# A change to a kernel

A Trainium2 kernel in raw Bass. Each change is traced through the code before it is run; then its result is given, and at the end why.

## The inputs

From the reference program:

~~~python
kernel_name = 'mk_vit_tower_d2_tok_img768_r4_2d0731'
~~~

The reference program's inputs, by name, type and shape:

~~~text
x: float32 [64, 3, 112, 112]
L0_tok_ln1_g: float32 [768]
L0_tok_ln1_b: float32 [768]
L0_tok_W: float32 [768, 192]
L0_tok_b: float32 [192]
L0_tok_ln2_g: float32 [192]
L0_tok_ln2_b: float32 [192]
L0_attn_W_qkv: float32 [192, 576]
L0_attn_b_qkv: float32 [576]
L0_attn_W_proj: float32 [192, 192]
L0_attn_b_proj: float32 [192]
L0_attn_W_gp: float32 [192, 49]
L0_attn_alpha: float32 [1]
L0_ffn_f_know: float32 [128, 192, 128]
L0_ffn_r_know: float32 [128, 128, 192]
L0_ffn_W_fk: float32 [192, 64]
L0_ffn_b_fk: float32 [64]
L0_ffn_W_rk: float32 [192, 64]
L0_ffn_b_rk: float32 [64]
L0_ffn_emb_fk: float32 [128, 64]
L0_ffn_emb_rk: float32 [128, 64]
L1_attn_qkv_w: float32 [576, 192]
L1_attn_qkv_b: float32 [576]
L1_attn_proj_w: float32 [192, 192]
L1_attn_proj_b: float32 [192]
L1_attn_temperature: float32 [1]
L1_ffn_switch_w: float32 [192, 8]
L1_ffn_switch_b: float32 [8]
L1_ffn_w1: float32 [8, 192, 768]
L1_ffn_b1: float32 [8, 768]
L1_ffn_w2: float32 [8, 768, 192]
L1_ffn_b2: float32 [8, 192]
~~~

## The kernel

This version passes the check below. Parts that the changes do not touch are left out, as marked.

~~~python
from contextlib import ExitStack
import concourse.bass as bass
from concourse import mybir
ALU = mybir.AluOpType
ACT = mybir.ActivationFunctionType
AX = mybir.AxisListType
F32 = mybir.dt.float32
I32 = mybir.dt.int32
U32 = mybir.dt.uint32
P = 128
IMAGES = 64
SEQ = 49
TOKENS = IMAGES * SEQ
TILES = -(-TOKENS // P)
PADDED = TILES * P
LAST = TOKENS - (TILES - 1) * P
GROUP = 5
TURNS = TILES // GROUP
D = 192
DH = D // 2
# ... lines 21 to 23 left out
SLOT = 64
# ... lines 25 to 29 left out
EXPERT_SLOTS = -(-CAPACITY // P) * P
# ... lines 31 to 38 left out
X_CHUNKS = 3
SLOT_TILES = -(-(4 * PADDED // P + NEURONS - 1) // NT_RING) * NT_RING
class Program:
    def __init__(self, nc, ctx):
        self.nc, self.ctx = nc, ctx
        self.of_stage, self.cleared = [], []
        self.software = {name: [nc.alloc_semaphore(f"{name}{i}") for i in range(n)] for name, n in (
            ("scatter0_sent", 1), ("nt0_stored", X_CHUNKS), ("comb0_gathered", GROUP), ("comb0_sent", 1),
            ("nt1_stored", X_CHUNKS), ("comb1_gathered", GROUP), ("comb1_sent", 1), ("moe_sent", 1), ("ex_stored", 2),
            ("fin_gathered", GROUP))}
    def sb(self, name, shape, dt=F32):
        return self.ctx.enter_context(self.nc.sbuf_tensor(name, shape, dt))
    def bank(self, name):
        return self.ctx.enter_context(self.nc.psum_tensor(name, [P, 512], F32))
    def lasting(self, name):
        return self.nc.alloc_semaphore(name)
    def sem(self, name):
        self.of_stage.append(self.nc.alloc_semaphore(name))
        return self.of_stage[-1]
    def stage(self, build, *args):
        self.of_stage = []
        build(self.nc, self, *args)
        for sem in self.cleared:
            self.nc.release_semaphore(sem)
        for sem in self.of_stage:
            self.nc.gpsimd.sem_clear(sem)
        self.cleared = self.of_stage
def row_to_all(dram_row, n, parts=P):
    return dram_row.rearrange("(a n) -> a n", a=1).broadcast_to([parts, n])
def load_constants(nc, p, m, a):
    s = m.sems
# ... lines 70 to 72 left out
    with nc.Block() as block:
        @block.sync
        def _(sp):
            for g in range(TURNS):
                t0 = g * GROUP
                n = GROUP if g < TURNS - 1 else GROUP - 1
                sp.dma_start(m.x_all[:, t0:t0 + n, :],
                             a["x"][t0 * P:(t0 + n) * P, :].rearrange("(t q) d -> q t d", q=P)).then_inc(s["c_x"][g], 16)
            for half in range(2):
                sp.dma_start(m.x_all[half * LAST:(half + 1) * LAST, TILES - 1, :],
                             a["x"][(TILES - 1) * P:TOKENS, :]).then_inc(s["c_x"][TURNS - 1], 16)
        @block.scalar
        def _(act):
            act.dma_start(m.w_tok[:, :, :], a["L0_tok_W"].rearrange("(c q) d -> q c d", q=P)).then_inc(s["c_tok"], 16)
            act.dma_start(m.g1[:, :], a["L0_tok_ln1_g"]).then_inc(s["c_tok"], 16)
            act.dma_start(m.b1[:, :], a["L0_tok_ln1_b"]).then_inc(s["c_tok"], 16)
            for name, dst in (("L0_tok_b", m.r_btok), ("L0_tok_ln2_g", m.r_g2), ("L0_tok_ln2_b", m.r_b2)):
                act.dma_start(dst[:, :], row_to_all(a[name], D)).then_inc(s["c_rows"], 16)
        @block.gpsimd
        def _(pool):
            pool.memset(m.ident[:, :], 0.0).then_inc(s["c_ident"], 1)
            pool.memset(m.minus_half[:, :], -0.5)
            pool.memset(m.plus_half[:, :], 0.5)
            pool.memset(m.ones[:, :], 1.0)
            pool.memset(m.zeros[:, :], 0.0).then_inc(s["c_ident"], 1)
            pool.wait_ge(s["c_ident"], 2)
            pool.affine_select(out=m.ident[:, :], in_=m.ident[:, :], compare_op=ALU.not_equal, fill=1.0,
                               base=0, pattern=[[-1, P]], channel_multiplier=1).then_inc(s["c_ident"], 1)
def load_later(sp, m, a):
    s = m.sems
    half = lambda w: w.rearrange("(h q) n -> q h n", h=2)
    for dst, src in ((m.w_qkv0[:, :, :], half(a["L0_attn_W_qkv"])), (m.w_gp[:, :, :], half(a["L0_attn_W_gp"])),
# ... lines 105 to 108 left out
        sp.dma_start(dst, src).then_inc(s["c_attn0"], 16)
# ... lines 110 to 127 left out
    for dst, src in ((m.w_qkv1[:, :, :], half(a["L1_attn_qkv_w"])), (m.w_proj1[:, :, :], half(a["L1_attn_proj_w"])),
# ... lines 129 to 132 left out
        sp.dma_start(dst, src).then_inc(s["c_attn1"], 16)
        m.n_attn1 += 16
    sp.wait_ge(s["c_ident"], 2)
    for g in range(TURNS):
        sp.wait_ge(s["c_x"][g], 16 if g < TURNS - 1 else 48)
# ... lines 138 to 147 left out
def rstd_of_variance(pool, m, mv, rstd, now, n, sem, before):
    pool.tensor_scalar(rstd[:, now], mv[:, now, 1], EPS, None, ALU.add).then_inc(sem, 1)
    pool.wait_ge(sem, before + 1)
    pool.tensor_tensor(rstd[:, now], rstd[:, now], m.minus_half[:, 0:n], ALU.pow).then_inc(sem, 1)
    pool.wait_ge(sem, before + 2)
def row_statistics(dve, m, mv, g, rows_ready, part, aggregated, stats, passed):
# ... lines 154 to 163 left out
    dve.tensor_copy(mv[:, tiles(g * GROUP, GROUP), :], m.mv_group[:, :, :]).then_inc(stats, 1)
    dve.wait_ge(stats, g + 1)
def patch_tokens(nc, p, m, a):
    s = m.sems
    folded, bias_ready, stats_part, stats_ready, rstd_step, shift_ready, xn_ready, turned, xt_ready, y_ready, \
        y_biased, y_part, y_stats, aggregated, y_aggregated, passed = [p.sem("tok_" + n) for n in (
            "folded", "bias_ready", "stats_part", "stats_ready", "rstd_step", "shift_ready", "xn_ready", "turned",
            "xt_ready", "y_ready", "y_biased", "y_part", "y_stats", "aggregated", "y_aggregated", "passed")]
    xt = m.xt_patches
    bn = m.bn[:, 0:GROUP * 12].rearrange("q (j n) -> q j n", j=GROUP)
    def xt_ps(j, lo, hi):
        bank = m.bank[2 * (j % 2) + lo // 4]
# ... lines 176 to 178 left out
    with nc.Block() as block:
        @block.sync
        def _(sp):
            load_later(sp, m, a)
        @block.vector
        def _(dve):
# ... lines 185 to 197 left out
            def token_rows(g):
                for j in range(GROUP):
                    dve.wait_ge(y_ready, g * GROUP + j + 1)
                    dve.tensor_tensor(one(m.h[:, tiles(g * GROUP + j), :]), y_ps(j), m.r_btok[:, :],
                                      ALU.add).then_inc(y_biased, 1)
# ... lines 203 to 216 left out
            for g in range(AHEAD, TURNS):
                dve.wait_ge(s["c_x"][g], 16 if g < TURNS - 1 else 48)
# ... lines 219 to 221 left out
            for g in range(TURNS - AHEAD, TURNS):
                token_rows(g)
        @block.gpsimd
        def _(pool):
            for g in range(TURNS):
                now = slice(g * GROUP, (g + 1) * GROUP)
                pool.wait_ge(stats_ready, g + 1)
                rstd_of_variance(pool, m, m.mv, m.rstd, now, GROUP, rstd_step, 2 * g)
                pool.tensor_tensor(m.shift[:, now], m.mv[:, now, 0], m.rstd[:, now], ALU.mult).then_inc(shift_ready, 1)
                pool.wait_ge(shift_ready, 2 * g + 1)
                pool.tensor_scalar(m.shift[:, now], m.shift[:, now], -1.0, None, ALU.mult).then_inc(shift_ready, 1)
        @block.scalar
        def _(act):
            def normalise(g, j):
                act.wait_ge(shift_ready, 2 * g + 2)
                act.activation(m.xn_patches[:, j, :], one(m.x_all[:, tiles(g * GROUP + j), :]), ACT.Identity, bias=m.shift[:, tiles(g * GROUP + j)],
                               scale=m.rstd[:, tiles(g * GROUP + j)]).then_inc(xn_ready, 1)
            def lift(g, j, before):
                act.wait_ge(turned, g * GROUP + j + 1)
                if before is not None:
                    act.wait_ge(y_ready, before + j + 1)
                act.activation(xt[:, j, 0:4 * P], xt_ps(j, 0, 4), ACT.Copy)
                act.activation(xt[:, j, 4 * P:6 * P], xt_ps(j, 4, 6), ACT.Copy).then_inc(xt_ready, 1)
# ... lines 245 to 249 left out
            with act.Fori(0, TURNS - 2) as g:
# ... lines 251 to 253 left out
            for j in range(GROUP):
                lift(TURNS - 1, j, (TURNS - 2) * GROUP)
        @block.tensor
        def _(pe):
# ... lines 258 to 269 left out
            def project(g, j):
                pe.wait_ge(xt_ready, g * GROUP + j + 1)
                pe.wait_ge(y_biased, g * GROUP + j // 4)
                for c in range(PCH):
                    mm = pe.matmul(y_ps(j), xt[:, j, c * P:(c + 1) * P], m.w_tok[:, c, :],
                                   start=(c == 0), stop=(c == PCH - 1))
                mm.then_inc(y_ready, 1)
# ... lines 277 to 279 left out
            with pe.Fori(0, TURNS - 1) as g:
                for j in range(GROUP):
                    turn(g + (j + 1) // GROUP, (j + 1) % GROUP)
                    project(g, j)
            for j in range(GROUP):
                if j + 1 < GROUP:
                    turn(TURNS - 1, j + 1)
                project(TURNS - 1, j)
def token_norm(nc, p, m):
# ... lines 289 to 298 stand in the diff
        def _(dve):
            gamma = m.r_g2[:, :].unsqueeze(1).broadcast_to([P, GROUP, D])
            beta = m.r_b2[:, :].unsqueeze(1).broadcast_to([P, GROUP, D])
            dve.wait_ge(rstd_step, 2)
            def group(g):
                rows = m.h[:, tiles(g * GROUP, GROUP), :]
                for j in range(GROUP):
                    t = tiles(g * GROUP + j)
                    ins = dve.tensor_scalar(one(m.h[:, t, :]), one(m.h[:, t, :]), one(m.mv2[:, t, 0:1]),
                                            m.rstd2[:, t], ALU.subtract, ALU.mult)
                ins.then_inc(centred, 1)
                dve.wait_ge(centred, g + 1)
                dve.tensor_tensor(rows, rows, gamma, ALU.mult).then_inc(scaled, 1)
                dve.wait_ge(scaled, g + 1)
                dve.tensor_tensor(rows, rows, beta, ALU.add).then_inc(shifted, 1)
                row_statistics(dve, m, m.mv, g, (shifted, g + 1), part, aggregated, stats, passed)
            by_groups(dve, group, lambda g: ln.rows(dve, g))
        @block.tensor
# ... lines 317 to 326 stand in the diff
        self.m, self.stats = m, stats
        self.rstd_step, self.xn_ready, self.turned, self.lifted = [p.sem(f"{name}_{n}") for n in (
            "rstd_step", "xn_ready", "turned", "lifted")]
    def rstd(self, pool, g):
        pool.wait_ge(self.stats, g + 1)
        rstd_of_variance(pool, self.m, self.m.mv, self.m.rstd, slice(g * GROUP, (g + 1) * GROUP), GROUP,
                         self.rstd_step, 2 * g)
    def rows(self, dve, g):
# ... lines 335 to 340 left out
    def turn(self, pe, g):
        m, n = self.m, len(self.BANKS)
        for t in range(g * GROUP, (g + 1) * GROUP):
            pe.wait_ge(self.xn_ready, t + 1)
            if t >= n:
                pe.wait_ge(self.lifted, t - n + 1)
            for c in range(2):
                mm = pe.transpose(m.bank[self.BANKS[t % n]][0:DH, c * P:(c + 1) * P], m.xn[:, t, c * DH:(c + 1) * DH],
                                  m.ident[:, :])
            mm.then_inc(self.turned, 1)
    def lift(self, act, g):
        m = self.m
        for t in range(g * GROUP, (g + 1) * GROUP):
            act.wait_ge(self.turned, t + 1)
            act.activation(m.xt[:, :, t * P:(t + 1) * P],
                           m.bank[self.BANKS[t % len(self.BANKS)]][0:DH, 0:2 * P].rearrange("q (c n) -> q c n", c=2),
                           ACT.Copy).then_inc(self.lifted, 1)
def by_groups(eng, make, rows):
    make(0)
    with eng.Fori(0, TURNS - 1) as g:
# ... lines 361 to 407 stand in the diff
    s = m.sems
    names = ("scores_ready", "row_max", "shift_ready", "v_out", "group_exp", "score_exp", "group_sum", "group_weights",
             "groups_turned", "groups_out", "group_ready", "mixed", "sum_inverse", "weights_ready", "weights_turned",
             "weights_out", "heads_ready", "heads_out", "gate", "v_ready")
    (scores_ready, row_max, shift_ready, v_out, group_exp, score_exp, group_sum, group_weights, groups_turned,
     groups_out, group_ready, mixed, sum_inverse, weights_ready, weights_turned, weights_out, heads_ready,
     heads_out, gate, v_ready) = [p.sem("a0_" + n) for n in names]
    SCALE = float(D) ** -0.5
    with ExitStack() as mem:
        sb = lambda n, shape: mem.enter_context(nc.sbuf_tensor("a0_" + n, shape, F32))
# ... lines 418 to 422 left out
        ge = sb("ge", [P, 2, SEQ])
        gw = sb("gw", [P, 2, SEQ])
        gw_t = sb("gw_t", [SEQ, P])
# ... lines 426 to 431 left out
        with nc.Block() as block:
            @block.tensor
            def _(pe):
                def scores(i):
# ... lines 436 to 439 left out
                    for h in range(2):
                        pe.matmul(S[i % 2][:, 0:P], pair_columns(m.qt, h, i), pair_columns(m.kt, h, i),
                                  start=(h == 0), stop=False)
                    pe.matmul(S[i % 2][:, 0:P], m.pair_row[:, :], m.pair_bar[:, :], start=False, stop=True)
                    for h in range(2):
                        mm = pe.matmul(GL[:, 0:SEQ], pair_columns(m.qt, h, i), m.w_gp[:, h, :], start=(h == 0), stop=(h == 1))
                    mm.then_inc(scores_ready, 1)
                def values(i):
                    if i:
                        pe.wait_ge(v_out, i)
                    for h in range(2):
                        mm = pe.matmul(V[:, 0:D], pair_columns(m.xs, h, i), m.w_qkv0[:, h, 2 * D:3 * D],
                                       start=(h == 0), stop=(h == 1))
                    mm.then_inc(v_ready, 1)
                def turn_groups(i):
# ... lines 455 to 457 left out
                    pe.transpose(GT[0:SEQ, 0:P], gw[:, i % 2, :], m.ident[:, :]).then_inc(groups_turned, 1)
# ... lines 459 to 468 left out
                def heads(i):
# ... lines 470 to 472 left out
                    for h in range(2):
                        mm = pe.matmul(O[0:DH, h * P:(h + 1) * P], v[:, i % 2, h * DH:(h + 1) * DH], weights_t[:, :],
                                       start=True, stop=True)
                    mm.then_inc(heads_ready, 1)
                pe.wait_ge(s["c_attn0"], m.n_attn0)
# ... lines 478 to 498 left out
            def _(dve):
                dve.wait_ge(gate, 1)
                dve.tensor_scalar(a_col[:, 1:2], a_col[:, 0:1], 1.0, None, ALU.add).then_inc(gate, 1)
# ... lines 502 to 504 left out
                dve.tensor_scalar(a_col[:, 1:2], a_col[:, 0:1], -1.0, 1.0, ALU.mult, ALU.add).then_inc(gate, 1)
                dve.wait_ge(gate, 4)
                def maxima(i, u, first=False):
                    dve.wait_ge(scores_ready, i + 1)
                    dve.reduce_max(peak[:, u, 0:1], S[u][:, 0:P], AX.X)
                    dve.reduce_max(peak[:, u, 1:2], GL[:, 0:SEQ], AX.X).then_inc(row_max, 1)
# ... lines 511 to 520 left out
                    dve.tensor_tensor(v[:, u, :], V[:, 0:D], m.r_bv0[:, :], ALU.add).then_inc(v_out, 1)
# ... lines 522 to 535 left out
            def _(act):
                act.wait_ge(s["c_attn0"], m.n_attn0)
# ... lines 538 to 544 left out
                def lift_groups(i, u):
                    act.wait_ge(groups_turned, i + 1)
                    act.wait_ge(group_ready, i)
                    act.activation(gw_t[:, :], GT[0:SEQ, 0:P], ACT.Copy).then_inc(groups_out, 1)
                def body(i, u, ahead):
                    act.wait_ge(weights_turned, i + 1)
                    act.wait_ge(heads_ready, i)
                    act.activation(weights_t[:, :], WT[:, 0:P], ACT.Copy).then_inc(weights_out, 1)
# ... lines 553 to 572 left out
def output_projection(nc, p, m, name, w, r_bias):
    ready, with_bias, added, part, aggregated, stats, passed = [p.sem(f"{name}_{n}") for n in (
        "ready", "with_bias", "added", "part", "aggregated", "stats", "passed")]
    ln = LayerNorm(p, m, name, stats)
    with nc.Block() as block:
        @block.tensor
        def _(pe):
            def project(g):
                for t in range(g * GROUP, (g + 1) * GROUP):
                    if t >= GROUP:
                        pe.wait_ge(added, t - GROUP + 1)
                    for h in range(2):
                        mm = pe.matmul(m.bank[t % GROUP][:, 0:D], m.at[:, h, t * P:(t + 1) * P], w[:, h, :],
                                       start=(h == 0), stop=(h == 1))
                    mm.then_inc(ready, 1)
            project(0)
            project(1)
            for g in range(TURNS):
                if g + 2 < TURNS:
                    project(g + 2)
                ln.turn(pe, g)
        @block.gpsimd
        def _(pool):
            with pool.Fori(0, TURNS) as g:
                rows = m.h[:, tiles(g * GROUP, GROUP), :]
                pool.tensor_tensor(rows, rows, r_bias[:, :].unsqueeze(1).broadcast_to([P, GROUP, D]), ALU.add)\
                    .then_inc(with_bias, 1)
            for g in range(TURNS):
                ln.rstd(pool, g)
        @block.scalar
        def _(act):
            for g in range(TURNS):
                ln.lift(act, g)
        @block.vector
        def _(dve):
            def group(g):
                dve.wait_ge(with_bias, g + 1)
                for j in range(GROUP):
                    dve.wait_ge(ready, g * GROUP + j + 1)
                    row = one(m.h[:, tiles(g * GROUP + j), :])
                    dve.tensor_tensor(row, row, m.bank[j][:, 0:D], ALU.add).then_inc(added, 1)
                row_statistics(dve, m, m.mv, g, (added, g * GROUP + GROUP), part, aggregated, stats, passed)
            by_groups(dve, group, lambda g: ln.rows(dve, g))
# ... lines 616 to 620 left out
def embeddings(nc, p, m):
    s = m.sems
    step, pstep, turned = [p.sem("emb_" + n) for n in ("step", "pstep", "turned")]
    norm = m.bn[:, 64:66]
    with nc.Block() as block:
# ... lines 626 to 643 left out
        def _(pool):
            pool.wait_ge(step, 1)
            pool.tensor_tensor(norm, norm, m.plus_half[:, 0:2], ALU.pow).then_inc(pstep, 1)
            pool.wait_ge(pstep, 1)
            pool.tensor_scalar(norm, norm, 1e-8, None, ALU.add).then_inc(pstep, 1)
        @block.tensor
        def _(pe):
            pe.wait_ge(step, 3)
            pe.transpose(m.bank[0][:, 0:P], m.emb[:, :], m.ident[:, :]).then_inc(turned, 1)
def route(nc, p, m):
    (z_ready, z_out, logits_ready, top, index, shifted, exp_done, mark, four_set, hot, hot_turned, hot_out, less, e4, dsum,
     denom, inverse, passed) = [p.sem("route_" + n) for n in (
         "z_ready", "z_out", "logits_ready", "top", "index", "shifted", "exp_done", "mark", "four_set", "hot",
         "hot_turned", "hot_out", "less", "e4", "dsum", "denom", "inverse", "passed")]
    N = PADDED // 8
    with ExitStack() as mem:
# ... lines 660 to 670 left out
        with nc.Block() as block:
# ... lines 672 to 699 left out
            def _(act):
                with act.Fori(0, 4) as c:
                    for b in range(2):
                        act.wait_ge(z_ready, 2 * c + b + 1)
                        act.activation(zt[:, bass.ds((2 * c + b) * N, N)], m.bank[b][:, 0:N], ACT.Identity,
                                       bias=m.b_route[:, :]).then_inc(z_out, 1)
                def tile(g, b):
                    t = 2 * g + b
                    for r in range(2):
                        act.wait_ge(shifted, t + 1)
                        act.wait_ge(exp_done, 4 * g)
                        act.activation(scratch[:, b, r, :], m.bank[2 * b + r][:, 0:P], ACT.Exp,
                                       bias=one(shift[:, tiles(t), r:r + 1]),
                                       accum_out=one(total[:, tiles(t), r:r + 1])).then_inc(exp_done, 1)
                    for r in range(2):
                        act.wait_ge(hot_turned, 2 * t + r + 1)
                        act.activation(m.chosen[r][:, bass.ds(t * P, P)], m.bank[4 + 2 * r + b][:, 0:P],
                                       ACT.Copy).then_inc(hot_out, 1)
# ... lines 718 to 721 left out
            def _(dve):
# ... lines 723 to 754 left out
                dve.scalar_tensor_tensor(sum4[:, :, :], total[:, :, :], 1e-8, sum4[:, :, :], ALU.mult,
                                         ALU.add).then_inc(denom, 1)
# ... lines 757 to 761 left out
def assign_slots(nc, p, m):
    names = ("counted", "masked", "step", "incl_ready", "owner_ready", "turned", "zmax", "slots_out", "w_step", "passed")
    counted, masked, step, incl_ready, owner_ready, turned, zmax, slots_out, w_step, passed = \
        [p.sem("slots_" + n) for n in names]
    with ExitStack() as mem:
# ... lines 767 to 777 left out
        with nc.Block() as block:
            @block.vector
            def _(dve):
# ... lines 781 to 818 left out
                with dve.Fori(0, TURNS) as g:
# ... lines 820 to 827 left out
                    dve.tensor_scalar(now, z8[:, :, 0:4], -1.0, None, ALU.add).then_inc(slots_out, 1)
# ... lines 829 to 848 left out
        def _(pool):
            pool.wait_ge(filled[0], filled[1])
            for t in range(TILES):
                for k in range(4):
                    pool.indirect_dma_start(out=dst, out_offset=bass.IndirectOffsetOnAxis(
                        ap=m.slots[:, t, r, k:k + 1], axis=0), in_=src[:, t, :], in_offset=None).then_inc(sent, 16)
            pool.wait_ge(sent, 16 * 4 * TILES)
def neuron_tiles(nc, p, m, r, slots_in, weights, slots_out, kh, kp, n):
    x_ready = [p.sem(f"nt{r}_x_ready{i}") for i in range(X_CHUNKS)]
    w_ready = [p.sem(f"nt{r}_w_ready{i}") for i in range(NT_RING)]
    turned, xt_out, o_ready, o_out = [p.sem(f"nt{r}_" + n) for n in ("turned", "xt_out", "o_ready", "o_out")]
    stored = p.software[f"nt{r}_stored"]
    K = kh * kp
    TURN = NT_RING
    PER = TURN // X_CHUNKS
# ... lines 864 to 867 left out
    xt = area(kp, TURN * kh * P).rearrange("q (t n) -> q t n", t=TURN)
    o = area(P, TURN * n).rearrange("q (t n) -> q t n", t=TURN)
    chunk = lambda dram, g, c: dram[bass.ds((g * TURN + c * PER) * P, PER * P), :].rearrange("(t q) d -> q t d", q=P)
    def turns(eng, turn):
        turn(0, None)
        with eng.Fori(0, LOOPS - 1) as g:
            turn(g + 1, g * TURN)
    with nc.Block() as block:
        @block.sync
        def _(sp):
            def turn(g, before):
# ... lines 879 to 881 left out
                for j in range(TURN):
                    if j % PER == 0:
                        if before is not None:
                            sp.wait_ge(turned, before + j + PER)
                        sp.dma_start(x[:, j:j + PER, :], chunk(slots_in, g, j // PER)).then_inc(x_ready[j // PER], 16)
                    if before is not None:
                        sp.wait_ge(o_ready, before + j + 1)
                    sp.dma_start(w[:, j, :, :].rearrange("q h n -> q (h n)"), weights[bass.ds(owners[j], 1), :, :].rearrange("e q n -> q (e n)"))\
                        .then_inc(w_ready[j], 16)
            turns(sp, turn)
        @block.gpsimd
        def _(pool):
            with pool.Fori(0, LOOPS) as g:
                for c in range(X_CHUNKS):
                    pool.wait_ge(o_out, g * TURN + (c + 1) * PER)
                    pool.dma_start(chunk(slots_out, g, c), o[:, c * PER:(c + 1) * PER, :]).then_inc(stored[c], 16)
            for c in range(X_CHUNKS):
                pool.wait_ge(stored[c], 16 * LOOPS)
        @block.tensor
        def _(pe):
            AHEAD = 3
            def turn(g, j, first=False):
                pe.wait_ge(x_ready[j // PER], 16 * g + 16)
# ... lines 905 to 909 left out
            def product(g, j, first=False):
# ... lines 911 to 914 left out
                for h in range(kh):
                    mm = pe.matmul(m.bank[4 + j % 4][:, 0:n], xt[:, j, h * P:(h + 1) * P], w[:, j, h, :],
# ... lines 917 to 924 left out
            with pe.Fori(0, LOOPS - 2) as g:
# ... lines 926 to 933 left out
        def _(act):
            def turn(g, before):
                for j in range(TURN):
                    act.wait_ge(turned, g * TURN + j + 1)
                    if before is not None:
                        act.wait_ge(o_ready, before + j + 1)
                    act.activation(xt[:, j, :], m.bank[j % 4][0:kp, 0:kh * P], ACT.Copy).then_inc(xt_out, 1)
            turns(act, turn)
        @block.vector
        def _(dve):
            def turn(g, before):
                for j in range(TURN):
                    if j % PER == 0 and before is not None:
                        dve.wait_ge(stored[j // PER], 16 * g)
                    dve.wait_ge(o_ready, g * TURN + j + 1)
                    dve.tensor_copy(o[:, j, :], m.bank[4 + j % 4][:, 0:n]).then_inc(o_out, 1)
            turns(dve, turn)
def combine(nc, p, m, r, slots_out, n, dst, scatter_to=None, filled=None):
    gathered = p.software[f"comb{r}_gathered"]
# ... lines 953 to 961 stand in the diff
            def scatter(t):
                pool.wait_ge(summed, t + 1)
                for k in range(4):
                    pool.indirect_dma_start(out=scatter_to, out_offset=bass.IndirectOffsetOnAxis(
                        ap=m.slots[:, t, 1, k:k + 1], axis=0), in_=dst[:, t, :], in_offset=None).then_inc(sent, 16)
            if scatter_to is not None:
                pool.wait_ge(filled[0], filled[1])
            for t in range(TILES):
                if t >= GROUP:
                    pool.wait_ge(summed, t - GROUP + 1)
                for k in range(4):
                    pool.indirect_dma_start(out=rows[:, t % GROUP, k, :], out_offset=None, in_=slots_out,
                                            in_offset=bass.IndirectOffsetOnAxis(ap=m.slots[:, t, r, k:k + 1], axis=0))\
                        .then_inc(gathered[t % GROUP], 16)
                if scatter_to is not None and t >= LAG:
                    scatter(t - LAG)
                if ln and t >= GROUP and t % GROUP == GROUP - 1:
                    ln.rstd(pool, t // GROUP - 1)
            if scatter_to is not None:
# ... lines 981 to 983 left out
            if ln:
                ln.rstd(pool, TURNS - 1)
        @block.vector
        def _(dve):
            def group(g):
                for j in range(GROUP):
# ... lines 990 to 992 left out
                    for k in range(4):
                        w = m.w4[:, tiles(t), r, k:k + 1].rearrange("q a k -> q (a k)")
                        if k == 0 and scatter_to is not None:
                            ins = dve.tensor_scalar(out, rows[:, j, k, :], w, None, ALU.mult)
                        else:
                            ins = dve.scalar_tensor_tensor(out, rows[:, j, k, :], w, out, ALU.mult, ALU.add)
                        if k < 3:
                            ins.then_inc(step, 1)
                            dve.wait_ge(step, 3 * t + k + 1)
                        else:
                            ins.then_inc(summed, 1)
# ... lines 1004 to 1009 stand in the diff
                    group(g)
        if ln:
            @block.tensor
# ... lines 1013 to 1022 stand in the diff
    with nc.Block() as block:
        @block.tensor
        def _(pe):
            pe.wait_ge(s["c_attn1"], m.n_attn1)
            for h in range(2):
                mm = pe.matmul(m.bank[0][:, 0:D], m.b_v1[:, h:h + 1].broadcast_to([DH, P]), m.w_proj1[:, h, :],
                               start=(h == 0), stop=(h == 1))
            mm.then_inc(ready, 1)
        @block.vector
        def _(dve):
            dve.wait_ge(s["c_attn1"], m.n_attn1)
            dve.tensor_scalar(m.score_scale[:, :], m.score_scale[:, :], 0.01, None, ALU.max).then_inc(scaled, 1)
            dve.wait_ge(scaled, 1)
            dve.reciprocal(m.score_scale[:, :], m.score_scale[:, :]).then_inc(scaled, 1)
            dve.wait_ge(scaled, 2)
            dve.tensor_scalar(m.score_scale[:, :], m.score_scale[:, :], float(HEAD) ** -0.5, None, ALU.mult)
            dve.wait_ge(ready, 1)
            dve.tensor_tensor(m.r_bproj1[:, :], m.r_bproj1[:, :], m.bank[0][:, 0:D], ALU.add)
def sparse_attention(nc, p, m):
    s = m.sems
# ... lines 1043 to 1045 left out
    (k_blocks, scores_ready, top1, rest1, top2, rest2, top3, shift_ready, mask_ready, exp_ready, kept_ready, v_ready,
     v_blocks, probs_turned, probs_out, heads_ready, inverse_ready, heads_scaled, heads_turned, heads_out,
     cleared, v_cleared, scores_out, passed) = [p.sem("a1_" + n) for n in names]
    NH, HB = HEADS, HEADS // 2
    VC = 2 * HEAD + 2
    KEYS = HB * SEQ
# ... lines 1052 to 1057 left out
    with ExitStack() as mem:
        sb = lambda n, shape, dt=F32: mem.enter_context(nc.sbuf_tensor("a1_" + n, shape, dt))
        kb = sb("kb", [DH, 2, 2, 2, KEYS])
        work = area(P, NH * SEQ).rearrange("q (h k) -> q h k", h=NH)
        ex = [area(P, NH * SEQ).rearrange("q (h k) -> q h k", h=NH) for _ in range(2)]
        sc = [area(P, NH * SEQ).rearrange("q (h k) -> q h k", h=NH) for _ in range(2)]
        mask = [area(P, KEYS).bitcast(mybir.dt.bfloat16).rearrange("q (h k) -> q h k", h=NH) for _ in range(2)]
        kept = [area(P, NH * SLOT).rearrange("q (h k) -> q h k", h=NH), sb("kept", [P, NH, SLOT])]
# ... lines 1066 to 1075 left out
        with nc.Block() as block:
            @block.tensor
            def _(pe):
                def columns(x, c, i, b):
                    return x[:, c, (2 * i + 1 + b) * SLOT:(2 * i + 2 + b) * SLOT]
                def scores(i):
# ... lines 1082 to 1084 left out
                    for c in range(2):
                        for b in range(2):
                            mm = pe.matmul(S[i % 2][c][b * SLOT:(b + 1) * SLOT, 0:KEYS], columns(m.qt, c, i, b),
# ... lines 1088 to 1136 left out
            def _(pool):
# ... lines 1138 to 1150 left out
                def keep(i, u, first=False):
# ... lines 1152 to 1155 left out
                    pool.tensor_tensor(kept[u][:, :, 0:SEQ], ex[u], mask[u], ALU.mult).then_inc(kept_ready, 1)
# ... lines 1157 to 1169 left out
            def _(dve):
                def select(i, u):
                    half = [range(n * HB, (n + 1) * HB) for n in range(2)]
                    def largest(top, x, n, done):
                        for h in half[n]:
                            ins = dve.max(top[:, h, :], x(h))
                        ins.then_inc(done, 1)
                    def without(top, x, n, done):
                        for h in half[n]:
                            ins = dve.match_replace(work[:, h, :], top[:, h, :], x(h), LOWEST)
                        ins.then_inc(done, 1)
# ... lines 1181 to 1228 left out
            def _(act):
                act.activation(vb[:, :, :, :, :].rearrange("q a b j c -> q (a b j c)"),
                               m.zeros[:, 0:1].broadcast_to([P, 4 * HB * VC]), ACT.Copy).then_inc(v_cleared, 1)
# ... lines 1232 to 1293 left out
def route_experts(nc, p, m):
    s = m.sems
    names = ("logits_ready", "step", "less", "exp_ready", "spread", "turned", "rows_out", "enough", "over_ready",
             "valued", "back_turned", "back_out")
    logits_ready, step, less, exp_ready, spread, turned, rows_out, enough, over_ready, valued, back_turned, \
        back_out = [p.sem("moe_" + n) for n in names]
# ... lines 1300 to 1310 left out
    rows, above, level, run = [area(PADDED) for _ in range(4)]
# ... lines 1312 to 1315 left out
    with nc.Block() as block:
# ... lines 1317 to 1337 left out
        def _(act):
            act.wait_ge(less, 1)
            act.activation(probs, probs, ACT.Exp).then_inc(exp_ready, 1)
            for b in range(BANKS):
                n = min(4, TILES - 4 * b) * P
                act.wait_ge(turned, min(4 * b + 4, TILES))
                act.activation(rows[:, 4 * b * P:4 * b * P + n], m.bank[b][:, 0:n], ACT.Copy).then_inc(rows_out, 1)
# ... lines 1345 to 1409 left out
def scatter_to_experts(nc, p, m):
    sent, = p.software["moe_sent"]
    with nc.Block() as block:
        @block.gpsimd
        def _(pool):
            pool.wait_ge(m.sems["c_fill_moe"], 16)
            for t in range(TILES):
                pool.indirect_dma_start(out=m.moe_in, out_offset=bass.IndirectOffsetOnAxis(
                    ap=m.moe_slot[:, t:t + 1], axis=0), in_=m.xn[:, t, :], in_offset=None).then_inc(sent, 16)
            pool.wait_ge(sent, 16 * TILES)
def experts(nc, p, m, a):
    s = m.sems
    x_ready, w_ready = [[p.sem(f"ex_{n}{u}") for u in range(2)] for n in ("x_ready", "w_ready")]
    stored = p.software["ex_stored"]
    bias_ready = p.sem("ex_bias_ready")
    turned, xt_out, h_ready, h_out, o_ready, o_out = [p.sem("ex_" + n) for n in (
# ... lines 1426 to 1434 left out
    xt = area(DH, 2 * 2 * EXPERT_SLOTS).rearrange("q (u h n) -> q u h n", u=2, h=2)
# ... lines 1436 to 1445 left out
    with nc.Block() as block:
        @block.sync
        def _(sp):
            sp.dma_start(r_down, row_to_all(a["L1_ffn_b2"].rearrange("e d -> (e d)"), EXPERTS * D)).then_inc(bias_ready, 16)
            with sp.Fori(0, EXPERTS // 2) as g:
                for u in range(2):
                    e = 2 * g + u
                    sp.wait_ge(turned, 2 * ST * g)
                    sp.dma_start(x[:, u, :, :], slots(m.moe_in, e)).then_inc(x_ready[u], 16)
                    sp.wait_ge(h_ready, 2 * FC * g)
                    sp.dma_start(w1[:, u, :, :], weights_of(w1_dram, e)).then_inc(w_ready[u], 16)
                    sp.wait_ge(o_ready, 2 * ST * g)
                    sp.dma_start(w2[:, u, :, :], weights_of(w2_dram, e)).then_inc(w_ready[u], 16)
        @block.gpsimd
        def _(pool):
            with pool.Fori(0, EXPERTS // 2) as g:
                for u in range(2):
                    pool.wait_ge(o_out, ST * (2 * g + u + 1))
                    pool.dma_start(slots(m.moe_out, 2 * g + u), o[:, u, :, :]).then_inc(stored[u], 16)
            for u in range(2):
                pool.wait_ge(stored[u], 16 * (EXPERTS // 2))
# ... lines 1467 to 1507 left out
        def _(act):
            with act.Fori(0, EXPERTS // 2) as g:
                for u in range(2):
                    e = 2 * g + u
                    act.wait_ge(o_ready, ST * e)
                    for f in range(FC):
                        act.wait_ge(h_ready, FC * e + f + 1)
                        act.activation(hid[:, f, :], m.bank[2 + f % 2][:, :], ACT.Gelu,
                                       bias=m.b_up[:, bass.ds(e, 1), f]).then_inc(h_out, 1)
        @block.vector
        def _(dve):
# ... lines 1519 to 1523 left out
            def rows(g, u):
                dve.wait_ge(stored[u], 16 * g)
                for t in range(ST):
                    dve.wait_ge(o_ready, ST * (2 * g + u) + t + 1)
                    dve.tensor_tensor(o[:, u, t, :], m.bank[4 + t][:, 0:D], r_down[:, bass.ds((2 * g + u) * D, D)],
                                      ALU.add).then_inc(o_out, 1)
# ... lines 1530 to 1538 left out
def finish(nc, p, m, out):
    gathered = p.software["fin_gathered"]
    first, second = [p.sem("fin_" + n) for n in ("first", "second")]
    stored = m.sems["out_stored"]
    rows = m.arena[:, 0:GROUP * D].rearrange("q (j d) -> q j d", j=GROUP)
    with nc.Block() as block:
        @block.gpsimd
        def _(pool):
            for t in range(TILES):
                if t >= GROUP:
                    pool.wait_ge(second, t - GROUP + 1)
                pool.indirect_dma_start(out=rows[:, t % GROUP, :], out_offset=None, in_=m.moe_out,
                                        in_offset=bass.IndirectOffsetOnAxis(ap=m.moe_row[:, t:t + 1], axis=0))\
                    .then_inc(gathered[t % GROUP], 16)
        @block.vector
        def _(dve):
            with dve.Fori(0, TURNS) as g:
                for j in range(GROUP):
                    t = g * GROUP + j
                    h = one(m.h[:, tiles(t), :])
                    dve.scalar_tensor_tensor(h, one(m.xn[:, tiles(t), :]), m.scale_xn[:, tiles(t)], h, ALU.mult,
                                             ALU.add).then_inc(first, 1)
                for j in range(GROUP):
                    t = g * GROUP + j
                    h = one(m.h[:, tiles(t), :])
                    dve.wait_ge(gathered[j], 16 * g + 16)
                    dve.wait_ge(first, g * GROUP + GROUP)
                    dve.scalar_tensor_tensor(h, rows[:, j, :], m.scale_out[:, tiles(t)], h, ALU.mult,
                                             ALU.add).then_inc(second, 1)
        @block.sync
        def _(sp):
            with sp.Fori(0, TURNS - 1) as g:
                sp.wait_ge(second, g * GROUP + GROUP)
                sp.dma_start(out[bass.ds(g * GROUP * P, GROUP * P), :].rearrange("(j q) d -> q j d", q=P),
                             m.h[:, tiles(g * GROUP, GROUP), :]).then_inc(stored, 16)
            sp.wait_ge(second, TILES)
            t0 = (TURNS - 1) * GROUP
            sp.dma_start(out[t0 * P:(TILES - 1) * P, :].rearrange("(j q) d -> q j d", q=P),
                         m.h[:, t0:TILES - 1, :]).then_inc(stored, 16)
            sp.dma_start(out[(TILES - 1) * P:TOKENS, :], m.h[0:LAST, TILES - 1, :]).then_inc(stored, 16)
            sp.wait_ge(stored, 16 * (TURNS + 1))
class Memory:
    def after_hidden(self):
        at = [PADDED]
        def area(parts, n):
            at[0] += n
            assert at[0] <= 6 * COLS
            return self.arena[0:parts, at[0] - n:at[0]]
        return area
def build(nc, a, out):
    with ExitStack() as ctx:
        p = Program(nc, ctx)
        m = Memory()
        m.sems = {}
        m.bank = [p.bank(f"bank{i}") for i in range(8)]
# ... lines 1594 to 1596 left out
        m.xt = p.sb("xt", [DH, 2, PADDED])
# ... lines 1598 to 1613 left out
        m.n_attn0 = 0
        m.qt, m.kt, m.xs = [m.arena[0:DH, i * 2 * COLS:(i + 1) * 2 * COLS].rearrange("q (h n) -> q h n", h=2)
                            for i in range(3)]
        m.at = m.xt
# ... lines 1618 to 1620 left out
        m.w_qkv0 = m.spare[0:DH, :].rearrange("q (h n) -> q h n", h=2)
        m.w_gp = p.sb("w_gp", [DH, 2, SEQ])
        m.w_proj0 = p.sb("w_proj0", [DH, 2, D])
        m.b_qk0 = p.sb("b_qk0", [DH, 4])
# ... lines 1625 to 1628 left out
        m.w_switch = p.sb("w_switch", [DH, 2, EXPERTS])
# ... lines 1630 to 1639 left out
        m.n_attn1 = 0
        m.w_qkv1 = p.sb("w_qkv1", [DH, 2, 3 * D])
        m.w_proj1 = p.sb("w_proj1", [DH, 2, D])
        m.b_qk1 = p.sb("b_qk1", [DH, 4])
        m.b_v1 = p.sb("b_v1", [DH, 2])
        m.r_bproj1 = p.sb("r_bproj1", [P, D])
        m.score_scale = p.sb("score_scale", [P, 1])
        m.head_mask = p.sb("head_mask", [DH, HEADS // 2])
# ... lines 1648 to 1653 left out
        m.w_route = p.sb("w_route", [DH, 2, 2 * R2])
# ... lines 1655 to 1665 left out
        m.hidden = m.arena[:, 0:PADDED].rearrange("q (t n) -> q t n", t=TILES)
        m.fk_in = nc.dram_tensor("fk_in", [SLOT_TILES * P, D], F32).ap()
        m.fk_out = nc.dram_tensor("fk_out", [SLOT_TILES * P, NEURONS], F32).ap()
        m.rk_in = nc.dram_tensor("rk_in", [SLOT_TILES * P, NEURONS], F32).ap()
        m.rk_out = nc.dram_tensor("rk_out", [SLOT_TILES * P, D], F32).ap()
        n = TILES * PATCH
        m.xt_patches = m.arena[:, n:n + GROUP * PATCH].rearrange("q (j d) -> q j d", j=GROUP)
        n += GROUP * PATCH
        m.w_tok = m.arena[:, n:n + PCH * D].rearrange("q (c d) -> q c d", c=PCH)
# ... lines 1675 to 1681 stand in the diff
        p.stage(route, m)
        p.stage(assign_slots, m)
        filled = (m.sems["c_fill"], 32)
        p.stage(scatter_rows, m, 0, m.xn, m.fk_in, filled)
        p.stage(neuron_tiles, m, 0, m.fk_in, a["L0_ffn_f_know"], m.fk_out, 2, DH, NEURONS)
        p.stage(combine, m, 0, m.fk_out, NEURONS, m.hidden, m.rk_in, filled)
# ... lines 1688 to 1694 stand in the diff
        p.stage(scatter_to_experts, m)
        p.stage(experts, m, a)
        p.stage(finish, m, out)
def _layouts(inputs):
    import numpy as np
    a = {n: np.ascontiguousarray(v) for n, v in inputs.items()}
    grid, side = 7, 16
    patches = a["x"].reshape(IMAGES, 3, grid, side, grid, side).transpose(0, 2, 4, 3, 5, 1)
    a["x"] = patches.reshape(TOKENS, PATCH)
    for n in ("L0_tok_ln1_g", "L0_tok_ln1_b"):
        a[n] = a[n].reshape(PCH, P).T
    a["L0_attn_b_qkv_cols"] = a["L0_attn_b_qkv"][:2 * D].reshape(4, DH).T
    a["L1_attn_qkv_w"], a["L1_attn_proj_w"] = a["L1_attn_qkv_w"].T, a["L1_attn_proj_w"].T
    a["L1_attn_qkv_b"] = a["L1_attn_qkv_b"].reshape(6, DH).T
    a["L0_ffn_f_know"] = a["L0_ffn_f_know"].reshape(NEURONS, 2, DH, NEURONS).transpose(0, 2, 1, 3).reshape(NEURONS, DH, 2 * NEURONS)
    a["L1_ffn_b1"] = a["L1_ffn_b1"].reshape(EXPERTS, HIDDEN // P, P).transpose(2, 0, 1)
    q = np.arange(P)
    columns = np.stack([q < SLOT, q >= SLOT])
    a["c_pair_row"] = columns.astype(np.float32)
    a["c_pair_bar"] = np.where(columns & (q % SLOT < SEQ), 0.0, -1e30).astype(np.float32)
    a["c_iota"] = np.arange(2 * P).astype(np.float32)
    a["c_upto"] = np.triu(np.ones((P, P), np.float32))
    a["c_head_mask"] = (np.arange(DH)[:, None] // HEAD == np.arange(HEADS // 2)).astype(np.float32)
# ... lines 1718 to 1723 left out
def kernel(**inputs):
# ... lines 1725 to 1733 left out
    return r.results[0]["out"].reshape(IMAGES, SEQ, D)
~~~

## The check

Each version is built for the chip and then run in the instruction-level simulator with its race detector on. The run must end, and the outputs must be finite and agree with the reference within bounds. A version can fail by a data race, a semaphore race, a deadlock, NaN or inf, wrong values, a read of memory that it has not written, or a refusal by the build. The simulator fills memory that was never written with NaN and refuses most reads of bytes that still belong to an earlier tile.

## Change 1, to the kernel above

~~~diff
--- before.py
+++ after.py
@@ -289,10 +289,12 @@
     rstd_step, centred, scaled, shifted, part, aggregated, stats, passed = [p.sem("tn_" + n) for n in (
         "rstd_step", "centred", "scaled", "shifted", "part", "aggregated", "stats", "passed")]
     ln = LayerNorm(p, m, "n0", stats)
+    qk = Projection(p, m, "qk0", m.w_qkv0, m.b_qk0, (m.sems["c_attn0"], m.n_attn0), ln.lifted)
     with nc.Block() as block:
         @block.gpsimd
         def _(pool):
             rstd_of_variance(pool, m, m.mv2, m.rstd2, slice(0, TILES), TILES, rstd_step, 0)
+            qk.clear_gaps(pool)
             for g in range(TURNS):
                 ln.rstd(pool, g)
         @block.vector
@@ -317,10 +319,14 @@
         def _(pe):
             for g in range(TURNS):
                 ln.turn(pe, g)
+                if g:
+                    qk.project(pe, g - 1)
+            qk.project(pe, TURNS - 1)
         @block.scalar
         def _(act):
             for g in range(TURNS):
                 ln.lift(act, g)
+                qk.take(act, g)
 class LayerNorm:
     BANKS = (5, 6, 7)
     def __init__(self, p, m, name, stats):
@@ -361,47 +367,47 @@
         make(g + 1)
         rows(g)
     rows(TURNS - 1)
-def project_qk(nc, p, m, name, w, bias, weights_loaded):
-    ready, q_out, k_out, x_out = [p.sem(f"{name}_{n}") for n in ("ready", "q_out", "k_out", "x_out")]
+class Projection:
     PER = 8
     N = PER * SEQ
-    def by_image(x, h, c):
-        return x[:, h, bass.ds((c * PER + 1) * SLOT, PER * SLOT)].rearrange("q (i k) -> q i k", k=SLOT)[:, :, 0:SEQ]
-    with nc.Block() as block:
-        @block.tensor
-        def _(pe):
-            pe.wait_ge(*weights_loaded)
-            with pe.Fori(0, IMAGES // PER) as c:
-                for o in range(4):
-                    pe.wait_ge(q_out if o < 2 else k_out, 2 * c)
-                    for h in range(2):
-                        mm = pe.matmul(m.bank[o][0:DH, 0:N], w[:, h, o * DH:(o + 1) * DH],
-                                       m.xt[:, h, bass.ds(c * N, N)], start=(h == 0), stop=(h == 1))
-                    mm.then_inc(ready, 1)
-        @block.scalar
-        def _(act):
-            act.wait_ge(*weights_loaded)
-            with act.Fori(0, IMAGES // PER) as c:
-                for o in range(2):
-                    act.wait_ge(ready, 4 * c + o + 1)
-                    act.activation(by_image(m.qt, o, c), m.bank[o][0:DH, 0:N].rearrange("q (i k) -> q i k", k=SEQ),
-                                   ACT.Identity, bias=bias[:, o:o + 1]).then_inc(q_out, 1)
-        @block.vector
-        def _(dve):
-            dve.wait_ge(*weights_loaded)
-            for x in (m.qt, m.kt, m.xs):
-                dve.memset(x[:, :, :].rearrange("q h (i k) -> q h i k", k=SLOT)[:, :, :, SEQ:SLOT], 0.0)
-            with dve.Fori(0, IMAGES // PER) as c:
-                for o in range(2):
-                    dve.wait_ge(ready, 4 * c + o + 3)
-                    dve.tensor_scalar(by_image(m.kt, o, c), m.bank[2 + o][0:DH, 0:N].rearrange("q (i k) -> q i k", k=SEQ),
-                                      bias[:, 2 + o:3 + o], None, ALU.add).then_inc(k_out, 1)
-        @block.gpsimd
-        def _(pool):
-            with pool.Fori(0, IMAGES // PER) as c:
+    def __init__(self, p, m, name, w, bias, loaded, lifted):
+        self.m, self.w, self.bias, self.loaded, self.lifted = m, w, bias, loaded, lifted
+        self.ready, self.out = [p.sem(f"{name}_{n}") for n in ("ready", "out")]
+    def clear_gaps(self, eng):
+        for x in (self.m.qt, self.m.kt, self.m.xs):
+            eng.memset(x[:, :, :].rearrange("q h (i k) -> q h i k", k=SLOT)[:, :, :, SEQ:SLOT], 0.0)
+    def turns(self, g):
+        done = lambda g: min(IMAGES // self.PER, g * GROUP * P // self.N)
+        return range(done(g), done(g + 1))
+    def project(self, pe, g):
+        m = self.m
+        if g == 0:
+            pe.wait_ge(*self.loaded)
+        pe.wait_ge(self.lifted, (g + 1) * GROUP)
+        for c in self.turns(g):
+            for o in range(4):
+                if c:
+                    pe.wait_ge(self.out, 4 * (c - 1) + o + 1)
                 for h in range(2):
-                    pool.tensor_copy(by_image(m.xs, h, c),
-                                     m.xt[:, h, bass.ds(c * N, N)].rearrange("q (i k) -> q i k", k=SEQ)).then_inc(x_out, 1)
+                    mm = pe.matmul(m.bank[o][0:DH, 0:self.N], self.w[:, h, o * DH:(o + 1) * DH],
+                                   m.xt[:, h, c * self.N:(c + 1) * self.N], start=(h == 0), stop=(h == 1))
+                mm.then_inc(self.ready, 1)
+    def take(self, act, g):
+        m = self.m
+        if g == 0:
+            act.wait_ge(*self.loaded)
+        act.wait_ge(self.lifted, (g + 1) * GROUP)
+        for c in self.turns(g):
+            columns = slice((c * self.PER + 1) * SLOT, ((c + 1) * self.PER + 1) * SLOT)
+            by_image = lambda x, h: x[:, h, columns].rearrange("q (i k) -> q i k", k=SLOT)[:, :, 0:SEQ]
+            for h in range(2):
+                act.activation(by_image(m.xs, h), m.xt[:, h, c * self.N:(c + 1) * self.N]
+                               .rearrange("q (i k) -> q i k", k=SEQ), ACT.Copy)
+            for o in range(4):
+                act.wait_ge(self.ready, 4 * c + o + 1)
+                act.activation(by_image(m.qt if o < 2 else m.kt, o % 2),
+                               m.bank[o][0:DH, 0:self.N].rearrange("q (i k) -> q i k", k=SEQ),
+                               ACT.Identity, bias=self.bias[:, o:o + 1]).then_inc(self.out, 1)
 def pair_columns(x, h, i):
     return x[:, h, (2 * i + 1) * SLOT:(2 * i + 3) * SLOT]
 def group_attention(nc, p, m):
@@ -953,9 +959,10 @@
     sent, = p.software[f"comb{r}_sent"]
     step, summed, part, aggregated, stats, passed = [p.sem(f"comb{r}_" + n) for n in (
         "step", "summed", "part", "aggregated", "stats", "passed")]
-    rows = m.after_hidden()(P, GROUP * 4 * n).rearrange("q (j k n) -> q j k n", j=GROUP, k=4)
-    ln = LayerNorm(p, m, "n2", stats) if scatter_to is None else None
-    with nc.Block() as block:
+    last = scatter_to is None
+    ln = LayerNorm(p, m, "n2", stats) if last else None
+    qk = Projection(p, m, "qk1", m.w_qkv1, m.b_qk1, (m.sems["c_attn1"], m.n_attn1), ln.lifted) if last else None
+    with nc.sbuf_tensor(f"comb{r}_rows", [P, GROUP, 4, n], F32) as rows, nc.Block() as block:
         @block.gpsimd
         def _(pool):
             LAG = 3
@@ -1004,6 +1011,7 @@
                 if ln:
                     row_statistics(dve, m, m.mv, g, (summed, g * GROUP + GROUP), part, aggregated, stats, passed)
             if ln:
+                qk.clear_gaps(dve)
                 by_groups(dve, group, lambda g: ln.rows(dve, g))
             else:
                 with dve.Fori(0, TURNS) as g:
@@ -1013,10 +1021,12 @@
             def _(pe):
                 for g in range(TURNS):
                     ln.turn(pe, g)
+                    qk.project(pe, g)
             @block.scalar
             def _(act):
                 for g in range(TURNS):
                     ln.lift(act, g)
+                    qk.take(act, g)
 def projection_bias(nc, p, m):
     s = m.sems
     ready, scaled = [p.sem("pb_" + n) for n in ("ready", "scaled")]
@@ -1675,7 +1685,6 @@
         p.stage(load_constants, m, a)
         p.stage(patch_tokens, m, a)
         p.stage(token_norm, m)
-        p.stage(project_qk, m, "qk0", m.w_qkv0, m.b_qk0, (m.sems["c_attn0"], m.n_attn0))
         p.stage(group_attention, m)
         p.stage(output_projection, m, "proj0", m.w_proj0, m.r_bproj0)
         p.stage(embeddings, m)
@@ -1688,7 +1697,6 @@
         p.stage(neuron_tiles, m, 1, m.rk_in, a["L0_ffn_r_know"], m.rk_out, 1, P, D)
         p.stage(combine, m, 1, m.rk_out, D, m.h)
         p.stage(projection_bias, m)
-        p.stage(project_qk, m, "qk1", m.w_qkv1, m.b_qk1, (m.sems["c_attn1"], m.n_attn1))
         p.stage(sparse_attention, m)
         p.stage(output_projection, m, "proj1", m.w_proj1, m.r_bproj1)
         p.stage(route_experts, m)
~~~

### Trace

1. Hunks in order.
- `token_norm`, first: builds `qk` (semaphores `qk0_ready`, `qk0_out`), and `qk.clear_gaps(pool)` writes the gap columns of `m.qt`, `m.kt`, `m.xs` in the arena.
- `token_norm`, second: the tensor queue gains `qk.project` (banks 0 to 3, one group late); the scalar queue gains `qk.take`.
- `project_qk` becomes class `Projection`: four semaphores become two, all evacuation and the `xs` copy move to the scalar engine, and the loops are unrolled by group.
- `combine`, first: `rows` leaves the arena for its own `sbuf_tensor`, and `qk` is built when `scatter_to is None`.
- `combine`, second and third: `clear_gaps(dve)`, `qk.project(pe, g)` after `ln.turn`, `qk.take(act, g)` after `ln.lift`.
- `build`: the two `project_qk` stages go.

2. Constants. TOKENS = 3136, TILES = 25, PADDED = 3200, TURNS = 5, N = 8 * 49 = 392, and there are 64 / 8 = 8 chunks. `done(g)` = min(8, 640g // 392) gives 0, 1, 3, 4, 6, 8 for g = 0 to 5. So `turns` yields {0}, {1,2}, {3}, {4,5}, {6,7}. Does each chunk lie within tokens already lifted? Chunk 0 ends at 392 ≤ 640; chunk 2 at 1176 ≤ 1280; chunk 3 at 1568 ≤ 1920; chunk 5 at 2352 ≤ 2560; chunk 7 at 3136 ≤ 3200. With `wait_ge(self.lifted, (g + 1) * GROUP)` on both queues, the reads of `m.xt` follow its writes.

3. New names and counts. `m.n_attn0` and `m.n_attn1` are summed in `load_later`, called in `patch_tokens`. Is that before they are read in the constructors? `p.stage(patch_tokens, m, a)` precedes `p.stage(token_norm, m)` and `combine`, so the totals are final. Both `project` and `take` wait for `loaded` at g = 0, which covers `w` on the tensor engine and `bias` on the scalar engine. `ln.lifted` is set in the constructor of `LayerNorm`, made one line earlier.

4. Banks. `LayerNorm.BANKS = (5, 6, 7)`; the projection uses `m.bank[o]`, o = 0 to 3, so the two sets are disjoint. Could a matmul overwrite a bank that the scalar engine still reads? For c ≥ 1 the tensor queue waits `out` ≥ 4(c-1)+o+1, which is exactly the increment after the read of (c-1, o). For c = 1, o = 0 it waits for 1; for c = 7, o = 3 it waits for 28. The counts match. 392 fp32 columns make 1568 bytes, within one 2 KiB bank as the Trainium skill's PSUM page asks, and each pair of matmuls opens with `start=(h == 0)`.

5. Queue order in `token_norm`. The new tensor program is turn(0), turn(1), project(0), turn(2), project(1), and so on, because `qk.project(pe, g - 1)` stands after `ln.turn(pe, g)`. The scalar program is lift(0), take(0), lift(1), take(1). Can turn(1) finish before take(0) does? The lines are:
`if t >= n: pe.wait_ge(self.lifted, t - n + 1)` with n = len(BANKS) = 3, and in `lift`, one `.then_inc(self.lifted, 1)` per tile.
turn(0): t = 0, 1, 2 need no lift; t = 3 needs `lifted` ≥ 1; t = 4 needs 2. lift(0) takes tiles 0 to 4 and brings `lifted` to 5.
turn(1): t = 5 needs 3, t = 6 needs 4, t = 7 needs 5; all are met. t = 8 needs 8 - 3 + 1 = 6.
`lifted` = 6 comes only from tile 5, which is in lift(1).

6. What stands before lift(1) on the scalar queue? take(0): it waits for `loaded` and `lifted` ≥ 5, both reachable. `turns(0)` = {0}, so it is not empty. It copies `xs` for two halves and reaches `act.wait_ge(self.ready, 4 * 0 + 0 + 1)`, that is `ready` ≥ 1. `ready` is incremented only in `project`, and chunk 0 belongs to project(0). project(0) is behind all of turn(1) on the tensor queue, and turn(1) stands at tile 8.

So the tensor queue waits for `lifted` = 6, which needs the scalar queue past `ready` ≥ 1, which needs the tensor queue past tile 8. Is there another writer of either semaphore? `self.lifted` is written in `lift` alone, `self.ready` in `project` alone, and the scalar body of `token_norm` has nothing else. Might hardware reordering help? The Trainium skill's TensorE page says only LDWEIGHTS is pulled ahead while matmuls keep program order, and project(0) sits behind an explicit wait. The cycle closes on every schedule.

7. The `combine` form, for comparison: turn(g) is followed at once by project(g). turn(0) needs `lifted` up to 2; project(0) needs 5, which lift(0) gives; take(0) then gets `ready` 1 to 4. turn(1) at t = 8 waits for 6, given by lift(1) after take(0). No cycle there; the one-group lag in `token_norm` is what makes it.

8. Arena reuse. In `token_norm` the gaps are written over the former patch area (`m.x_all`, `m.xt_patches`, `m.w_tok`), whose users printed are in `patch_tokens`, an earlier block. In `combine` r = 1 the old `rows` shared the arena with `qt`, `kt` and `xs`; the move out separates them. For r = 1, `rows` takes 5 * 4 * 192 * 4 = 15360 bytes per partition; the total cannot be formed, as many allocations are left out. The gap writes and `take` writes touch columns 49 to 63 and 0 to 48 of a slot, so they are disjoint.

9. Removed waits. The vector engine no longer waits for `c_attn0` itself; in `group_attention` its use of `m.r_bv0` comes with the value product, and the tensor queue there begins with `pe.wait_ge(s["c_attn0"], m.n_attn0)`. The wait of `maxima` on `scores_ready` follows from that queue too.

10. Weighing. The hang at tile 8 of `token_norm` is certain, rests on printed lines only, and comes before any output exists. A space refusal over `rows` would come at build time but nothing shown supports it. The forecast is a deadlock: the tensor queue at `lifted` ≥ 6 against the scalar queue at `ready` ≥ 1.

Verdict before the run: it deadlocks (chance of passing: 3 in 100).

### Result

The version deadlocked.

~~~text
DeadlockException: Deadlock detected!
simulate(): machine quiescent with 21 timeline(s) still parked — deadlock:
  core 0 I-1270: parked on SemWait { wait: SyncWait { sync_type: semaphore, id: 170, ant_name: Some("n0_lifted"), wait_mode: sem_ge_imm, wait_value: Some(6), wait_reg: None }, receive_overhead_ns: 29 }
  core 0 I-1451: parked on SemWait { wait: SyncWait { sync_type: semaphore, id: 171, ant_name: Some("qk0_ready"), wait_mode: sem_ge_imm, wait_value: Some(1), wait_reg: None }, receive_overhead_ns: 8 }
[cut]
~~~

## Trying a fix

Steps 5 and 6 found this fault. I-1270 is the tensor queue in turn(1), at the n0_lifted wait for 6 before tile 8; I-1451 is the scalar queue in take(0), at qk0_ready for 1. The scalar order must follow the tensor queue's one-group lag.

~~~diff
--- before.py
+++ after.py
@@ -327,5 +327,7 @@
             for g in range(TURNS):
                 ln.lift(act, g)
-                qk.take(act, g)
+                if g:
+                    qk.take(act, g - 1)
+            qk.take(act, TURNS - 1)
 class LayerNorm:
     BANKS = (5, 6, 7)
~~~

The scalar queue now runs lift(0), lift(1), take(0), so tile 5 raises n0_lifted to 6 before any wait on qk0_ready. Each later lift(g) follows take(g - 2), whose project(g - 2) stands before turn(g). All counts and chunk ranges stay. The remaining risk is a fault the early stop hid: an arena overlap in left-out lines, or something in the rewritten combine. Chance of passing: 88 in 100.

The patched version passed the check.

The run confirms that the new scalar order removes the deadlock and that no second fault shows in the simulator; the patched version was not run on a chip. The patch cures the fault. It keeps the change's one-group lag on the tensor queue and gives up only the place of each take directly after its own lift. `combine` needs no mending, since project(g) directly follows turn(g) there.

## Why change 1 failed

A queue issues its waits in order, so where turn(1) needs part of lift(1), as it does with three banks, a projection one group late needs its take behind at least that part of lift(1). A take one group late meets this; it is not the only order that does, since project(g) directly after turn(g), as in `combine`, also breaks the cycle. The rule comes from the code. Before the change `project_qk` was a block of its own after `token_norm`, so no lift stood behind a projection's evacuation.

A chip would hang as well, because the printed instructions that could raise either semaphore further stand behind these two waits; the Trainium skill's page on debugging hangs lists unsatisfiable semaphore waits as a cause. That is not run.

The trace in hindsight. The forecast was right, and steps 5 and 6 decided it and hold. Step 8 leaves out that `load_constants`, an earlier block still, also writes `m.x_all` and `m.w_tok`; this does not bear on the verdict. The chunk split {0}, {1,2}, {3}, {4,5}, {6,7}, the wait of 28 and the 15360 bytes recount.

Step 9 leans on left-out lines of `group_attention`, where the vector engine's wait before reading `V` is not shown. The patched version settles, for the simulator, the doubts over space for `rows`, arena reuse and the removed waits, since the repair touches only the scalar order.

To carry over. When work of two queues is merged into existing loops with one side delayed by a group, write out both queues' orders for the first two groups and check that no wait of the undelayed queue needs something that the delayed queue issues only behind a wait which the undelayed queue satisfies only later in its own order.
